# A change to a kernel

A Trainium2 kernel in Tile for eight cores. Each change is traced through the code before it is run; then its result is given, and at the end why.

## The inputs

From the reference program:

~~~python
kernel_name = 'mk_rec_standalone_d1_rec_r8_ec5f32'
_drawn_inputs = setup_float32
def setup_float32(seed: int=0):
    np.random.seed(seed)
    _w = jnp.asarray
    def _rec_inputs():
        import jax
        import jax.numpy as jnp
        _rk = jax.random.key(0)
        r_x0 = jax.random.bernoulli(jax.random.fold_in(_rk, 1), 1e-05, (1024, 12500)).astype(jnp.float32)
        r_x1 = jax.random.bernoulli(jax.random.fold_in(_rk, 2), 2e-05, (1024, 6250)).astype(jnp.float32)
        r_x2 = jax.random.bernoulli(jax.random.fold_in(_rk, 3), 5e-05, (1024, 2500)).astype(jnp.float32)
        r_x3 = jax.random.bernoulli(jax.random.fold_in(_rk, 4), 0.0001, (1024, 1250)).astype(jnp.float32)
        r_x4 = jax.random.bernoulli(jax.random.fold_in(_rk, 5), 0.0002, (1024, 625)).astype(jnp.float32)
        r_x5 = jax.random.bernoulli(jax.random.fold_in(_rk, 6), 0.0005, (1024, 250)).astype(jnp.float32)
        r_x6 = jax.random.bernoulli(jax.random.fold_in(_rk, 7), 0.001, (1024, 1000)).astype(jnp.float32)
        r_x7 = jax.random.bernoulli(jax.random.fold_in(_rk, 8), 0.002, (1024, 500)).astype(jnp.float32)
        r_x8 = jax.random.bernoulli(jax.random.fold_in(_rk, 9), 0.005, (1024, 200)).astype(jnp.float32)
        r_x9 = jax.random.bernoulli(jax.random.fold_in(_rk, 10), 0.01, (1024, 100)).astype(jnp.float32)
        return (r_x0, r_x1, r_x2, r_x3, r_x4, r_x5, r_x6, r_x7, r_x8, r_x9)
    r_x0, r_x1, r_x2, r_x3, r_x4, r_x5, r_x6, r_x7, r_x8, r_x9 = _rec_inputs()
    def _L0_rec_setup():
        import jax, jax.numpy as jnp
        import numpy as np
        VOCABS = [12500, 6250, 2500, 1250, 625, 250, 1000, 500, 200, 100]
        BATCH = 1024
        EMB_DIM = 64
        key = jax.random.key(0)
        inp = {}
        for i, v in enumerate(VOCABS):
            key, k_idx, k_w = jax.random.split(key, 3)
            idx = jax.random.randint(k_idx, (BATCH,), 0, v)
            inp[f'x{i}'] = jax.nn.one_hot(idx, v, dtype=jnp.float32)
            inp[f'w{i}'] = jax.random.normal(k_w, (v, EMB_DIM), dtype=jnp.float32) * 0.05
        return inp
    _L0_rec_all = _L0_rec_setup()
    _L0_rec_in = {k: v for k, v in _L0_rec_all.items() if k in ('w0', 'w1', 'w2', 'w3', 'w4', 'w5', 'w6', 'w7', 'w8', 'w9')}
    del _L0_rec_all
    return {'r_x0': r_x0, 'r_x1': r_x1, 'r_x2': r_x2, 'r_x3': r_x3, 'r_x4': r_x4, 'r_x5': r_x5, 'r_x6': r_x6, 'r_x7': r_x7, 'r_x8': r_x8, 'r_x9': r_x9, 'L0_rec_w0': _L0_rec_in['w0'], 'L0_rec_w1': _L0_rec_in['w1'], 'L0_rec_w2': _L0_rec_in['w2'], 'L0_rec_w3': _L0_rec_in['w3'], 'L0_rec_w4': _L0_rec_in['w4'], 'L0_rec_w5': _L0_rec_in['w5'], 'L0_rec_w6': _L0_rec_in['w6'], 'L0_rec_w7': _L0_rec_in['w7'], 'L0_rec_w8': _L0_rec_in['w8'], 'L0_rec_w9': _L0_rec_in['w9']}
def setup_float32(seed=0):
    import zlib
    import numpy as np
    out = dict(_drawn_inputs(seed))
    spreads = {}
    factors = {}
    for name, (base, spread) in spreads.items():
        noise = np.random.default_rng([zlib.crc32(name.encode()), seed]).standard_normal(out[name].shape)
        drawn = base * np.exp(spread * noise) if base else spread * noise
        out[name] = jnp.asarray(drawn.astype(out[name].dtype))
    for name, factor in factors.items():
        out[name] = (out[name] * factor).astype(out[name].dtype)
    return out
def setup_inputs():
    return {k: jnp.asarray(v).astype(jnp.bfloat16) for k, v in setup_float32(0).items()}
~~~

## The kernel

This version passes the check below. Lines that stand in the diff are not repeated here, as marked.

~~~python
import math
import numpy as np
from concourse import bass, mybir
from concourse.libnrt import PhysicalAddress, get_dma_mask_from_physical, logical_to_physical_core_id
BF = mybir.dt.bfloat16
F32 = mybir.dt.float32
U32 = mybir.dt.uint32
ET = mybir.EngineType
ACTF = mybir.ActivationFunctionType
ALU = mybir.AluOpType
V = [12500, 6250, 2500, 1250, 625, 250, 1000, 500, 200, 100]
NH = 8
XW = 896
NXT = 4
NPS = 3
ROLE = [0, 6, 7, 1, 2, 3, 4, 5]
END = 1000
def input_shard_spec():
    return {}
class Part:
    def __init__(self, table, off, g0, starts, width, lo=0, hi=None):
        self.t, self.off, self.g0, self.starts, self.width = table, off, g0, starts, width
        self.lo, self.hi = lo, hi
def plan(role):
    if role == 0:
        segs = [(0, 5), (320, 5), (640, 1)]
        parts = [(0, 0, 0, [9940 + 640 * g for g in range(4)], 640), (9, 640, 0, [0, 25, 50, 75], 25)]
    elif role <= 5:
        segs = [(0, 4), (256, 4), (512, 5)]
        base, wd, t = {1: (0, 828, 0), 2: (3312, 828, 0), 3: (6624, 829, 0), 4: (0, 782, 1), 5: (3122, 782, 1)}[role]
        parts = [(t, 0, 0, [base + wd * g for g in range(4)], wd)]
    elif role == 6:
        segs = [(0, 5), (320, 5), (640, 4)]
        parts = [
            (2, 0, 0, [0, 625, 1250, 1875], 625),
            (7, 640, 0, [0, 248], 256),
            (8, 640, 2, [0], 256),
        ]
    else:
        segs = [(0, 5), (320, 5), (640, 4)]
        parts = [
            (3, 0, 0, [0, 310, 620, 930], 320),
            (4, 320, 0, [0, 310], 320),
            (5, 320, 2, [0], 256),
            (6, 640, 0, [0, 248, 496, 744], 256),
        ]
    return segs, parts
SLOTS = {
    0: [(9, [(2, 0, 128)]), (0, [(0, 0, 128), (1, 0, 128)])],
    6: [(2, [(0, 0, 128), (1, 0, 128)]), (7, [(2, 0, 64)]), (8, [(2, 64, 32)])],
    7: [(3, [(0, 0, 128)]), (4, [(1, 0, 64)]), (5, [(1, 64, 32)]), (6, [(2, 0, 128)])],
}
SENDS = {6: [(0, 1, 192), (1, 2, 512)], 7: [(0, 4, 256)]}
def x_loads(role, h):
    segs, parts = plan(role)
    out = []
    for t, off, g0, starts, wd in parts:
        stride = starts[1] - starts[0] if len(starts) > 1 else 0
        groups = [(g0, starts, wd)]
        if h == NH - 1 and starts[-1] + wd > V[t]:
            groups = [(g0, starts[:-1], wd)] if len(starts) > 1 else []
            groups.append((g0 + len(starts) - 1, starts[-1:], V[t] - starts[-1]))
# ... lines 63 to 69 stand in the diff
                c, n = segs[cut[-1]]
                b = min(off + ww, c + 64 * n)
                out.append((cut, t, a, gg, len(ss), stride, ss[0] + a - off, b - a))
    return out
def x_pads(role, h):
    segs, _ = plan(role)
    width = segs[-1][0] + 64 * segs[-1][1]
    holes = []
    for g in range(4):
        cov = sorted((a, a + wd) for _, _, a, gg, ng, _, _, wd in x_loads(role, h) if gg <= g < gg + ng)
        at = 0
        for a, b in cov + [(width, width)]:
            if a > at:
                holes.append([g, 1, at, a])
            at = max(at, b)
    if {(a, b) for _, _, a, b in holes} and all((0, 1) and sum(1 for q in holes if q[2:] == p[2:]) == 4 for p in holes):
        return [[0, 4, a, b] for a, b in sorted({(a, b) for _, _, a, b in holes})]
    return holes
def w_plan(role):
    segs, parts = plan(role)
    loads, zeroed, masks = [], set(), {}
    for t, off, g0, starts, wd in parts:
        for si, (c, n) in enumerate(segs):
            if not (c < off + wd and off < c + 64 * n):
                continue
            run, lo = 2 * n, c - off
            d = starts[1] - starts[0] if len(starts) > 1 else 0
            full = [g for g, s in enumerate(starts) if s + lo + 32 * run <= V[t]]
            if len(starts) < 4 or len(full) < len(starts):
                zeroed.add(si)
            if full:
                loads.append((si, 32 * g0, 32 * len(full), t, starts[0] + lo, d, len(full), run))
            for g in range(len(full), len(starts)):
                first = starts[g] + lo
                rows = V[t] - first
                p = 32 * (g0 + g)
                if rows >= run:
                    loads.append((si, p, rows // run, t, first, 0, 1, run))
                if rows % run:
                    loads.append((si, p + rows // run, 1, t, first + rows // run * run, 0, 1, rows % run))
            for g in range(1, len(starts)):
                dup = max(0, min(starts[g - 1] + wd, V[t]) - starts[g] - lo)
                assert dup % run == 0
                if dup:
                    masks.setdefault(si, []).append((32 * (g0 + g), dup // run))
    return loads, zeroed, masks
def phys_of(logical, node):
    return PhysicalAddress.from_phys(logical_to_physical_core_id(logical, node, trn_type="TRN2"), node_id=node)
class Track:
    def __init__(self, engines, sems):
        self.e, self.s = engines, sems
        self.n = {k: 0 for k in engines}
        self.seen = {k: {} for k in engines}
        self.wr, self.rd = {}, {}
    def wait(self, eng, token, **kw):
        sem, val, name = token
        if self.seen[eng].get(name, 0) < val:
            self.e[eng].wait_ge(sem, val, **kw)
            self.seen[eng][name] = val
    def mark(self, key, token):
        self.wr.setdefault(key, []).append(token)
    def need(self, eng, reads, writes, strict=False):
        toks = []
        for k in reads:
            toks += self.wr.get(k, [])
        for k in writes:
            toks += [t for t in self.wr.get(k, []) + self.rd.get(k, []) if strict or t[2] != eng]
        best = {}
        for t in toks:
            if t[2] == eng == "pe":
                continue
            if t[1] > best.get(t[2], (None, 0, None))[1]:
                best[t[2]] = t
        for t in best.values():
            self.wait(eng, t)
    def op(self, eng, fn, reads=(), writes=(), more=False):
        self.need(eng, reads, writes)
        inst = fn()
        self.n[eng] += 1
        inst.then_inc(self.s[eng], 1)
        tok = (self.s[eng], self.n[eng], eng)
        for k in writes:
            if more:
                self.wr.setdefault(k, []).append(tok)
            else:
                self.wr[k] = [tok]
                self.rd[k] = []
        for k in reads:
            self.rd.setdefault(k, []).append(tok)
        return tok
    def close(self):
        for k, e in self.e.items():
            left = END - self.n[k]
            assert left > 0
            e.drain().then_inc(self.s[k], left)
def kernel(tc, ins, outs):
    nc = tc.nc
    xs = [ins[f"r_x{i}"] for i in range(10)]
    ws = [ins[f"L0_rec_w{i}"] for i in range(10)]
    out = outs[0]
    eye_dram = nc.inline_tensor(np.eye(128).astype(mybir.dt.np(BF)), name="eyes")
    def dram(t, offset, pattern):
        return bass.AP(t.tensor if hasattr(t, "tensor") else t, offset, pattern)
    import contextlib
    with contextlib.ExitStack() as st:
        pool = st.enter_context(tc.sbuf_pool(name="sb", bufs=1))
        pps = st.enter_context(tc.psum_pool(name="pps", bufs=1))
        x = [pool.tile([128, 4 * XW], BF, name=f"x{h}") for h in range(NH)]
        w = pool.tile([128, 14 * 128], BF, name="w")
        wm = pool.tile([128, 3 * 640], BF, name="wm")
        msk = pool.tile([128, 4], F32, name="msk")
        dummy = pool.tile([128, 256], BF, name="dummy")
        w2 = pool.tile([128, 14 * 128], BF, name="wsq")
        xt = [pool.tile([128, 14 * 128], F32, name=f"xt{i}") for i in range(NXT)]
        x2 = [pool.tile([128, 14 * 256], BF, name=f"xsq{i}") for i in range(NXT)]
        eye = pool.tile([128, 128], BF, name="eye")
# ... lines 186 to 191 stand in the diff
        E = {"sp": nc.sync, "act": nc.scalar, "pool": nc.gpsimd, "dve": nc.vector, "pe": nc.tensor}
        S = {k: tc.alloc_semaphore(f"s_{k}", fresh=True) for k in E}
        sx = {(h, s): tc.alloc_semaphore(f"sx{h}_{s}", fresh=True) for h in range(NH) for s in range(3)}
        sw = [tc.alloc_semaphore(f"sw{s}", fresh=True) for s in range(3)]
        swp = [tc.alloc_semaphore(f"swp{s}", fresh=True) for s in range(3)]
# ... lines 197 to 202 stand in the diff
            for arm in nc.switch_core_id(engines=list(E.values()), n=256):
                rank = arm.logical % 8
                role = ROLE[rank]
                T = Track(E, S)
                segs, _ = plan(role)
                ns = len(segs)
                j0s = [sum(n for _, n in segs[:i]) for i in range(ns)]
                slots = SLOTS.get(role, [(None, [(i, 0, 128) for i in range(ns)])])
                nsl = len(slots)
                masked = {}
                for i, (_, chunks) in enumerate(slots):
                    if chunks[0][2] < 128:
                        masked[i] = 640 * len(masked)
                loads, zeroed, masks = w_plan(role)
                wcount = [[0, 0, 0], [0, 0, 0]]
                def wcols(si, rows):
                    a = j0s[si] * 128
                    return slice(a, a + rows * 64)
                for si in sorted(zeroed):
                    sl = wcols(si, 2 * segs[si][1])
                    T.op("pool", lambda: nc.gpsimd.memset(w[:, sl].bitcast(U32), 0), writes=[("w", si)])
                def load_w(l, eng):
                    si, p0, np_, t, row, d, ng, rows = l
                    T.need(eng, [], [("w", si)] if si in zeroed else [], strict=True)
                    T.e[eng].dma_start(
                        out=w[p0 : p0 + np_, wcols(si, rows)],
# ... lines 229 to 235 stand in the diff
                def pad(h, eng):
                    for g, ng, a, b in x_pads(role, h):
                        p0, np_ = 32 * g, 32 * ng
                        if a % 2:
                            v = x[h][:].rearrange("p (k c) -> p k c", k=4)[p0 : p0 + np_, :, a : a + 1]
                            T.op(eng, lambda: T.e[eng].memset(v, 0.0), writes=[("xp", h)], more=True)
                            a += 1
                        if b > a:
                            v = x[h][:].bitcast(U32).rearrange("p (k c) -> p k c", k=4)[p0 : p0 + np_, :, a // 2 : b // 2]
                            T.op(eng, lambda: T.e[eng].memset(v, 0), writes=[("xp", h)], more=True)
                order = []
                def load_x(h):
                    T.need("sp", [("xp", h)], [])
                    x3 = x[h][:].rearrange("p (k c) -> p k c", k=4)
                    loads_h = x_loads(role, h)
                    for first in sorted({cut[0] for cut, *_ in loads_h}):
                        if len(order) >= ahead:
                            T.wait("sp", order[-ahead])
                        sem, name, n = sx[h, first], f"sx{h}_{first}", 0
                        for cut, t, a, g0, ng, d, c, wd in loads_h:
                            if cut[0] == first:
                                nc.sync.dma_start(
                                    out=x3[32 * g0 : 32 * (g0 + ng), :, a : a + wd],
                                    in_=dram(xs[t], h * 128 * V[t] + c, [[d, ng], [V[t], 128], [1, wd]]),
                                ).then_inc(sem, 16)
                                n += 16
                                segs_here = cut
                        order.append((sem, n, name))
                        for s in segs_here:
                            T.wr[("x", h, s)] = [order[-1]] + T.wr.get(("xp", h), [])
                T.op("dve", lambda: nc.vector.memset(dummy[:].bitcast(U32), 0), writes=["dummy"])
                def warm():
                    for i in range(15):
                        m = nc.tensor.matmul(red[:, 0:256], lhsT=dummy[:, 0:128], rhs=dummy[:], start=True, stop=True)
                    return m
                T.op("pe", warm, reads=["dummy"], writes=["r0"])
                pad(0, "dve")
                pad(1, "dve")
                if masks:
                    T.op("dve", lambda: nc.vector.memset(msk[:], 1.0), writes=["msk"])
                    T.need("dve", ["msk"], [])
                    for si, drops in masks.items():
                        for p0, np_ in drops:
                            T.op("dve", lambda: nc.vector.memset(msk[p0 : p0 + np_, si : si + 1], 0.0), writes=["msk"], more=True)
                if masked:
                    T.op("pool", lambda: nc.gpsimd.memset(wm[:].bitcast(U32), 0), writes=["wm"])
                    T.wait("pool", (S["pool"], T.n["pool"], "pool"))
                for h in range(NH):
# ... lines 284 to 297 stand in the diff
                    T.op("dve", lambda: nc.vector.memset(w[0:1, wcols(0, 6)], 0.0), writes=[("w", 0)], more=True)
                for si in range(ns):
                    sl = wcols(si, 2 * segs[si][1])
                    m = dict(scale=msk[:, si : si + 1]) if si in masks else {}
                    T.op("act", lambda: nc.scalar.activation(out=w2[:, sl], in_=w[:, sl], func=ACTF.Square, **m), reads=[("w", si), "msk"], writes=[("w2", si)])
                def mask_mul(o, si, p0, np_):
                    i = w[p0 : p0 + np_, wcols(si, 2 * segs[si][1])]
                    if si in masks:
                        return nc.vector.tensor_scalar(out=o, in0=i, scalar1=msk[p0 : p0 + np_, si : si + 1], scalar2=None, op0=ALU.mult)
                    return nc.vector.tensor_copy(out=o, in_=i)
                shared = {slots[i][1][0][0] for i in masked}
                def mask_weights(s):
                    if s in masks and s not in shared:
                        T.op("dve", lambda: mask_mul(w[:, wcols(s, 2 * segs[s][1])], s, 0, 128), reads=[("w2", s), "msk"], writes=[("w", s)], more=True)
                    for i, at in masked.items():
                        if slots[i][1][0][0] != s:
                            continue
                        ((_, p0, np_),) = slots[i][1]
                        n = 128 * segs[s][1]
                        o = wm[p0 : p0 + np_, at : at + n]
                        T.op("dve", lambda: mask_mul(o, s, p0, np_), reads=[("w", s), "msk"], writes=["wm"], more=True)
                def transpose(h, s):
                    c, n = segs[s]
                    src = x[h][:].bitcast(F32).rearrange("p (k c) -> p k c", k=4)[:, :, c // 2 : c // 2 + 32 * n]
# ... lines 322 to 337 stand in the diff
                def products(h, which):
                    p = ps[h % NPS]
                    xv = view(xt[h % NXT][:].bitcast(BF), 0)
                    for s in which:
                        for i, (_, pieces) in enumerate(slots):
                            if s not in [q[0] for q in pieces]:
                                continue
                            o = p[:, 512 - 64 * (nsl - i) : 512 - 64 * (nsl - i) + 64]
                            total = sum(2 * segs[q][1] for q, _, _ in pieces)
                            def go():
                                at = started.get((h, i), 0)
                                for j in range(j0s[s], j0s[s] + segs[s][1]):
                                    for par in range(2):
                                        c = (j - j0s[s] if i in masked else j) * 128 + par * 64
                                        m = nc.tensor.matmul(
                                            o,
                                            lhsT=xv[:, j, :, par],
                                            rhs=wm[:, masked[i] + c : masked[i] + c + 64] if i in masked else w[:, c : c + 64],
                                            start=at == 0,
                                            stop=at == total - 1,
                                        )
                                        at += 1
                                started[h, i] = at
                                return m
                            T.op(
                                "pe", go, reads=[("xt", h % NXT, s), "wm" if i in masked else ("w", s)],
                                writes=[("ps", h % NPS)], more=any(k[0] == h for k in started),
                            )
                def squares(h, order):
# ... lines 367 to 377 stand in the diff
                                        lhsT=xv[:, j, :, par],
                                        rhs=w2[:, j * 128 + par * 64 : j * 128 + par * 64 + 64],
                                        start=at == 0,
                                        stop=at == total - 1,
                                    )
                                    at += 1
# ... lines 384 to 400 stand in the diff
                def ndma(r):
# ... lines 402 to 524 stand in the diff
~~~

## The check

Each version is built for the chip and then run in the instruction-level simulator with its race detector on. The run must end, and the outputs must be finite and agree with the reference within bounds. A version can fail by a data race, a semaphore race, a deadlock, NaN or inf, wrong values, a read of memory that it has not written, or a refusal by the build. The simulator fills memory that was never written with NaN and refuses most reads of bytes that still belong to an earlier tile. Tile gives a tile its slot at its first write; tiles of one tag take their slots in the order in which the code first writes them, while other ready work may be reordered; a deadlock over slots is found when the kernel is built.

## Change 1, to the kernel above

~~~diff
--- before.py
+++ after.py
@@ -63,7 +63,7 @@
         for gg, ss, ww in groups:
             mine = [i for i, (c, n) in enumerate(segs) if c < off + ww and off < c + 64 * n]
             cuts = [[i] for i in mine]
-            if role == 6 and 0 < h < NH - 1:
+            if role == 6 and 0 < h < NH - 2:
                 cuts = [mine]
             for cut in cuts:
                 a = max(off, segs[cut[0]][0])
@@ -186,6 +186,7 @@
         raw = [pool.tile([128, 384], BF, name=f"raw{b}") for b in range(NH)]
         stg = [pool.tile([128, 896], BF, name=f"stg{b}") for b in range(NH)]
         ot = [pool.tile([128, 704], BF, name=f"ot{b}") for b in range(NH)]
+        fin = pool.tile([128, 64], BF, name="fin")
         tq = [pool.tile([128, 192], F32, name=f"tq{i}") for i in range(2)]
         ps = [pps.tile([128, 1024], F32, name=f"ps{i}") for i in range(NPS)]
         red = pps.tile([128, 1024], F32, name="red")
@@ -197,6 +198,8 @@
         se = tc.alloc_semaphore("se", fresh=True)
         ssend = tc.alloc_semaphore("ssend", fresh=True)
         srecv = [tc.alloc_semaphore(f"srecv{b}", fresh=True) for b in range(NH)]
+        srece = tc.alloc_semaphore("srece", fresh=True)
+        srecq = tc.alloc_semaphore("srecq", fresh=True)
         everything = [t[:] for t in [*x, w, wm, msk, dummy, w2, *xt, *x2, eye, *raw, *stg, *tq, *ps, red]]
         done = {(S[k], END): list(everything) for k in E}
         with tc.tile_critical(name="all", done=done):
@@ -229,7 +232,7 @@
                         in_=dram(ws[t], row * 64, [[d * 64, ng], [rows * 64, np_ // ng], [1, rows * 64]]),
                     ).then_inc((swp if eng == "pool" else sw)[si], 16)
                     wcount[eng == "pool"][si] += 16
-                split = (len(loads) + 2) // 2 if role >= 6 else len(loads)
+                split = (len(loads) + 2) // 2 if role >= 6 else 2 if role == 0 else len(loads)
                 for l in loads[:split]:
                     load_w(l, "act")
                 ahead = 4
@@ -284,14 +287,14 @@
                     if h > 1:
                         pad(h, "pool" if role >= 6 and h % 2 == 0 else "dve")
                     load_x(h)
+                    if h == 3 and rank == 0:
+                        nc.sync.dma_start(out=eye[:], in_=eye_dram[:, :]).then_inc(se, 16)
+                        T.wr["eye"] = [(se, 16, "se")]
                     if h == 0:
                         for l in loads[split:]:
                             load_w(l, "pool")
                 if role >= 6:
                     T.wait("pool", (S["pool"], T.n["pool"], "pool"))
-                if rank == 0:
-                    nc.scalar.dma_start(out=eye[:], in_=eye_dram[:, :]).then_inc(se, 16)
-                    T.wr["eye"] = [(se, 16, "se")]
                 for si in range(ns):
                     T.wr[("w", si)] = [(sw[si], wcount[0][si], f"sw{si}"), (swp[si], wcount[1][si], f"swp{si}")]
                 if role == 5:
@@ -322,16 +325,18 @@
                     src = src.rearrange("p k (r j) -> p j k r", r=32)
                     dst = xt[h % NXT][:, j0s[s] * 128 : (j0s[s] + n) * 128]
                     T.op("dve", lambda: nc.vector.transpose(out=dst, in_=src), reads=[("x", h, s)], writes=[("xt", h % NXT, s)])
-                def square(h, s, eng, a, b, part):
-                    lo = j0s[s] * 256
-                    o = x2[h % NXT][:, lo + a : lo + b]
-                    i = xt[h % NXT][:].bitcast(BF)[:, lo + a : lo + b]
+                def square(h, s, eng, a, b):
+                    if b <= a:
+                        return
+                    js = range(j0s[s] + a, j0s[s] + b)
+                    o = x2[h % NXT][:, js[0] * 256 : js[-1] * 256 + 256]
+                    i = xt[h % NXT][:].bitcast(BF)[:, js[0] * 256 : js[-1] * 256 + 256]
                     fn = {
                         "act": lambda: nc.scalar.activation(out=o, in_=i, func=ACTF.Square),
                         "dve": lambda: nc.vector.tensor_tensor(out=o, in0=i, in1=i, op=ALU.mult),
                         "pool": lambda: nc.gpsimd.tensor_tensor(out=o, in0=i, in1=i, op=ALU.mult),
                     }[eng]
-                    T.op(eng, fn, reads=[("xt", h % NXT, s)], writes=[("x2", h % NXT, s, part)])
+                    T.op(eng, fn, reads=[("xt", h % NXT, s)], writes=[("x2", h % NXT, j) for j in js])
                 def view(t, s):
                     return t.rearrange("p (j r two) -> p j r two", two=2, r=128)
                 started = {}
@@ -367,11 +372,15 @@
                     p = ps[h % NPS]
                     xv = view(x2[h % NXT][:], 0)
                     total = sum(2 * n for _, n in segs)
+                    assert sum(2 * (b - a) for _, a, b in order) == total
                     at = 0
-                    for s in order:
+                    for s, a, b in order:
+                        if b <= a:
+                            continue
+                        js = range(j0s[s] + a, j0s[s] + b)
                         def go():
                             nonlocal at
-                            for j in range(j0s[s], j0s[s] + segs[s][1]):
+                            for j in js:
                                 for par in range(2):
                                     m = nc.tensor.matmul(
                                         p[:, 512:576],
@@ -384,17 +393,20 @@
                             return m
                         T.op(
                             "pe", go,
-                            reads=[("x2", h % NXT, s, q) for q in range(2)] + [("w2", s)],
-                            writes=[("ps", h % NPS)], more=True,
+                            reads=[("x2", h % NXT, j) for j in js] + [("w2", s)],
+                            writes=[("psq", h % NPS)], more=at > 0,
                         )
                 def finish_step(h):
                     n = 64 * (nsl + 1)
                     src = ps[h % NPS][:, 576 - n : 576]
                     if rank == 0:
                         T.op("act", lambda: nc.scalar.activation(out=ot[h][:, 640:704], in_=src[:, 0:64], func=ACTF.Copy), reads=[("ps", h % NPS)], writes=[("o9", h)])
-                        T.op("act", lambda: nc.scalar.activation(out=stg[h][:, 0:128], in_=src[:, 64:192], func=ACTF.Copy), reads=[("ps", h % NPS)], writes=[("stg", h)])
+                        T.op("act", lambda: nc.scalar.activation(out=stg[h][:, 0:128], in_=src[:, 64:192], func=ACTF.Copy), reads=[("ps", h % NPS), ("psq", h % NPS)], writes=[("stg", h)])
+                    elif role >= 6 and h == NH - 1:
+                        T.op("dve", lambda: nc.vector.tensor_copy(out=raw[h][:, 0 : n - 64], in_=src[:, 0 : n - 64]), reads=[("ps", h % NPS)], writes=[("raw", h)])
+                        T.op("act", lambda: nc.scalar.activation(out=raw[h][:, n - 64 : n], in_=src[:, n - 64 : n], func=ACTF.Copy), reads=[("psq", h % NPS)], writes=[("rawq", h)])
                     else:
-                        T.op("act", lambda: nc.scalar.activation(out=raw[h][:, 0:n], in_=src, func=ACTF.Copy), reads=[("ps", h % NPS)], writes=[("raw", h)])
+                        T.op("act", lambda: nc.scalar.activation(out=raw[h][:, 0:n], in_=src, func=ACTF.Copy), reads=[("ps", h % NPS), ("psq", h % NPS)], writes=[("raw", h)])
                 root = phys_of(arm.logical - rank, arm.node_id_4)
                 def mask_from(phys):
                     return get_dma_mask_from_physical(phys % 128, root.phys)
@@ -402,123 +414,158 @@
                     return bin(mask_from(phys_of(arm.logical - rank + r, arm.node_id_4).phys)).count("1")
                 nsent = 0
                 def send(h):
-                    nonlocal nsent
                     T.need("pool", [("raw", h)], [])
                     mask = mask_from(int(arm))
-                    def go(o, i):
+                    last = h == NH - 1
+                    def go(o, i, sem):
                         nonlocal nsent
-                        nc.gpsimd.remote_dma(o, i, srecv[h], ssend, root.pnc, root.rid, mask)
+                        nc.gpsimd.remote_dma(o, i, sem, ssend, root.pnc, root.rid, mask)
                         nsent += bin(mask).count("1")
                     if role < 6:
-                        go(stg[h][:, role * 128 : role * 128 + 128], raw[h][:, 0:128])
+                        go(stg[h][:, role * 128 : role * 128 + 128], raw[h][:, 0:128], srecv[h])
                     else:
                         for s0, n, col in SENDS[role]:
-                            go(ot[h][:, col : col + 64 * n], raw[h][:, 64 * s0 : 64 * (s0 + n)])
+                            go(ot[h][:, col : col + 64 * n], raw[h][:, 64 * s0 : 64 * (s0 + n)], srece if last else srecv[h])
                         q = 768 + 64 * (role - 6)
-                        go(stg[h][:, q : q + 64], raw[h][:, 64 * nsl : 64 * nsl + 64])
-                def reduce_block(b):
+                        T.need("pool", [("rawq", h)], [])
+                        go(stg[h][:, q : q + 64], raw[h][:, 64 * nsl : 64 * nsl + 64], srecq if last else srecv[h])
+                def add(o, srcs, start, stop):
+                    for i, m in enumerate(srcs):
+                        r = nc.tensor.matmul(o, lhsT=eye[:], rhs=m, start=start and i == 0, stop=stop and i == len(srcs) - 1)
+                    return r
+                def arrived(sem, total, tiles):
+                    nc.tensor.wait_ge(sem, total, synchronizes=[nc.tensor.lower_ap(t) for t in tiles])
+                def parts_of(b):
                     sg, o = stg[b], ot[b]
-                    final = b == NH - 1
-                    keys = ["r0", "r1"] if final else [f"r{b % 2}"]
-                    T.need("pe", [("stg", b), ("o9", b), "eye"], keys)
-                    total = sum(ndma(r) * (1 + len(SENDS.get(ROLE[r], []))) for r in range(1, 8))
-                    nc.tensor.wait_ge(srecv[b], total, synchronizes=[nc.tensor.lower_ap(sg[:]), nc.tensor.lower_ap(o[:])])
-                    def acc(c0, srcs):
-                        for i, m in enumerate(srcs):
-                            r = nc.tensor.matmul(red[:, c0 : c0 + m.shape[-1]], lhsT=eye[:], rhs=m, start=i == 0, stop=i == len(srcs) - 1)
-                        return r
                     tab = [o[:, 192 + 64 * i : 256 + 64 * i] for i in range(8)]
                     both = [sg[:, 128 * r : 128 * r + 128] for r in range(6)]
+                    return tab, both, [sg[:, 768:832], sg[:, 832:896]]
+                def bank(b):
+                    t, c, before = {
+                        4: (ps[2], 0, [("ps", 2), ("psq", 2)]),
+                        5: (ps[2], 512, [("ps", 2), ("psq", 2)]),
+                        6: (ps[0], 0, [("ps", 0), ("psq", 0)]),
+                    }.get(b, (red, 512 * (b % 2), [f"r{b % 2}"]))
+                    return t[:, c : c + 384], before, f"r{b % 2}" if t is red else f"late{b}"
+                def reduce_block(b):
+                    R, before, key = bank(b)
+                    tab, both, qs = parts_of(b)
+                    T.need("pe", [("stg", b), ("o9", b), "eye"], before)
+                    arrived(srecv[b], sum(ndma(r) * (1 + len(SENDS.get(ROLE[r], []))) for r in range(1, 8)), [stg[b][:], ot[b][:]])
+                    def sums():
+                        add(R[:, 0:128], both[:4], True, True)
+                        add(R[:, 128:256], both[4:], True, True)
+                        add(R[:, 256:320], tab, True, True)
+                        return add(R[:, 320:384], qs, True, True)
+                    T.op("pe", sums, writes=[key])
+                def reduce_sums(b):
+                    R, _, key = bank(b)
+                    t, o = tq[b % 2], ot[b]
+                    R = R.rearrange("p (c e) -> p c e", c=3)
+                    T.op("dve", lambda: nc.vector.tensor_reduce(out=t[:, 0:128], in_=R.rearrange("p c e -> p e c"), op=ALU.add, axis=mybir.AxisListType.X), reads=[key], writes=[("tq", b % 2)])
+                    e = T.op("act", lambda: nc.scalar.activation(out=o[:, 64:192].rearrange("p (c e) -> p c e", c=2), in_=R[:, 0:2, 0:64], func=ACTF.Copy), reads=[key], writes=[("oe", b)])
+                    T.op("act", lambda: nc.scalar.activation(out=t[:, 128:192], in_=t[:, 0:64], func=ACTF.Square, scale=math.sqrt(0.5)), reads=[("tq", b % 2)], writes=[("tq2", b % 2)])
+                    done.setdefault((S["act"], e[1]), []).append(ot[b][:])
+                def reduce_last(b):
+                    t = tq[b % 2]
+                    f = T.op("dve", lambda: nc.vector.scalar_tensor_tensor(
+                        out=ot[b][:, 0:64], in0=t[:, 64:128], scalar=-0.5, in1=t[:, 128:192], op0=ALU.mult, op1=ALU.add,
+                    ), reads=[("tq2", b % 2), ("tq", b % 2)], writes=[("of", b)])
+                    done.setdefault((S["dve"], f[1]), []).append(ot[b][:])
+                def reduce_final():
+                    b = NH - 1
+                    tab, both, qs = parts_of(b)
                     own = [m[:, 0:64] for m in both]
-                    qs = [m[:, 64:128] for m in both] + [sg[:, 768:832], sg[:, 832:896]]
-                    if final:
-                        def sums():
-                            acc(0, own + tab)
-                            return acc(64, qs)
-                        def big():
-                            acc(512, own[:4])
-                            return acc(576, own[4:])
-                        T.op("pe", sums, writes=["r0"])
-                        T.op("pe", big, writes=["r1"])
-                    else:
-                        c0 = 512 * (b % 2)
-                        def sums():
-                            acc(c0, both[:4])
-                            acc(c0 + 128, both[4:])
-                            acc(c0 + 256, tab)
-                            return acc(c0 + 320, qs[6:])
-                        T.op("pe", sums, writes=keys)
-                    return lambda: reduce_rest(b, keys)
-                def reduce_rest(b, keys):
-                    t, sg, o = tq[b % 2], stg[b], ot[b]
-                    if b == NH - 1:
-                        T.op("act", lambda: nc.scalar.activation(out=t[:, 128:192], in_=red[:, 0:64], func=ACTF.Square, scale=math.sqrt(0.5)), reads=["r0"], writes=[("tq", b % 2)])
-                        f = T.op("dve", lambda: nc.vector.scalar_tensor_tensor(
-                            out=o[:, 0:64], in0=red[:, 64:128], scalar=-0.5, in1=t[:, 128:192], op0=ALU.mult, op1=ALU.add,
-                        ), reads=["r0", ("tq", b % 2)], writes=[("of", b)])
-                        e = T.op("act", lambda: nc.scalar.activation(out=o[:, 64:192], in_=red[:, 512:640], func=ACTF.Copy), reads=["r1"], writes=[("oe", b)])
-                    else:
-                        c0 = 512 * (b % 2)
-                        R = red[:, c0 : c0 + 384].rearrange("p (c e) -> p c e", c=3)
-                        T.op("dve", lambda: nc.vector.tensor_reduce(out=t[:, 0:128], in_=R.rearrange("p c e -> p e c"), op=ALU.add, axis=mybir.AxisListType.X), reads=keys, writes=[("tq", b % 2)])
-                        e = T.op("act", lambda: nc.scalar.activation(out=o[:, 64:192].rearrange("p (c e) -> p c e", c=2), in_=R[:, 0:2, 0:64], func=ACTF.Copy), reads=keys + [("tq", b % 2)], writes=[("oe", b)])
-                        T.op("dve", lambda: nc.vector.scalar_tensor_tensor(
-                            out=t[:, 128:192], in0=t[:, 0:64], scalar=0.5, in1=t[:, 0:64], op0=ALU.mult, op1=ALU.mult,
-                        ), reads=[("tq", b % 2)], writes=[("tq2", b % 2)])
-                        f = T.op("dve", lambda: nc.vector.scalar_tensor_tensor(
-                            out=o[:, 0:64], in0=t[:, 64:128], scalar=-0.5, in1=t[:, 128:192], op0=ALU.mult, op1=ALU.add,
-                        ), reads=[("tq2", b % 2)], writes=[("of", b)])
-                    done[(S["act"], e[1])] = [ot[b][:]]
-                    done[(S["dve"], f[1])] = [ot[b][:]]
-                rest = []
+                    t, o = tq[b % 2], ot[b]
+                    T.need("pe", [("stg", b), ("o9", b), "eye"], ["r0", "r1"])
+                    arrived(srecv[b], sum(ndma(r) for r in range(1, 8) if ROLE[r] < 6), [stg[b][:]])
+                    def first():
+                        add(red[:, 64:128], own[:4], True, True)
+                        add(red[:, 128:192], own[4:], True, True)
+                        add(red[:, 512:576], [m[:, 64:128] for m in both], True, False)
+                        return add(red[:, 0:64], own, True, False)
+                    T.op("pe", first, writes=["r0", "r1"])
+                    arrived(srece, sum(ndma(r) * len(SENDS[ROLE[r]]) for r in range(1, 8) if ROLE[r] >= 6), [o[:]])
+                    m = T.op("pe", lambda: add(red[:, 0:64], tab, False, True), writes=["r0"], more=True)
+                    T.op("act", lambda: nc.scalar.activation(out=t[:, 128:192], in_=red[:, 0:64], func=ACTF.Square, scale=math.sqrt(0.5)), reads=["r0"], writes=[("tq2", b % 2)])
+                    e = T.op("act", lambda: nc.scalar.activation(out=o[:, 64:192], in_=red[:, 64:192], func=ACTF.Copy), reads=["r0"], writes=[("oe", b)])
+                    done.setdefault((S["act"], e[1]), []).append(o[:])
+                    arrived(srecq, sum(ndma(r) for r in range(1, 8) if ROLE[r] >= 6), [stg[b][:]])
+                    T.op("pe", lambda: add(red[:, 512:576], qs, False, True), writes=["r1"], more=True)
+                    f = T.op("dve", lambda: nc.vector.scalar_tensor_tensor(
+                        out=fin[:], in0=red[:, 512:576], scalar=-0.5, in1=t[:, 128:192], op0=ALU.mult, op1=ALU.add,
+                    ), reads=["r1", ("tq2", b % 2)], writes=["fin"])
+                    done.setdefault((S["dve"], f[1]), []).append(fin[:])
+                waiting = []
+                runs = {}
                 for h in range(NH):
                     last = h == NH - 1
-                    cut = {0: 768, 6: 1024, 7: 1024}.get(role, 768)
-                    width = [256 * n for _, n in segs]
+                    N = [n for _, n in segs]
+                    tail = last and role >= 6
                     def prepare(s):
                         transpose(h, s)
                         if h == 0:
                             mask_weights(s)
                     prepare(0)
-                    square(h, 0, "pool", 0, min(cut, width[0]), 0)
+                    cut = {0: 3, 6: 4, 7: 4}.get(role, 3) if not tail else 3
+                    square(h, 0, "pool", 0, cut)
+                    if tail:
+                        prepare(1)
+                        prepare(2)
+                        square(h, 1, "dve", 0, 3)
+                        square(h, 2, "dve", 0, N[2])
+                        products(h, [0])
+                        squares(h - 1, runs[h - 1])
+                        products(h, [1])
+                        products(h, [2])
+                        square(h, 0, "act", cut, N[0])
+                        finish_step(h - 1)
+                        send(h - 1)
+                        square(h, 1, "act", 3, N[1])
+                        runs[h] = [(0, cut, N[0]), (0, 0, cut), (1, 0, 3), (1, 3, N[1]), (2, 0, N[2])]
+                        continue
                     prepare(1)
-                    square(h, 0, "dve", cut, width[0], 1)
-                    square(h, 1, "act", 0, width[1], 0)
+                    square(h, 0, "dve", cut, N[0])
+                    square(h, 1, "act", 0, N[1])
                     products(h, [0])
                     if h:
-                        squares(h - 1, [1, 0, 2][:ns] if ns == 3 else [1, 0])
+                        squares(h - 1, runs[h - 1])
                         finish_step(h - 1)
                         if rank:
                             send(h - 1)
+                    runs[h] = [(1, 0, N[1]), (0, 0, cut), (0, cut, N[0])]
                     if ns == 3:
                         products(h, [1])
                         prepare(2)
-                        half = width[2] // 2 if last else 0
-                        if last:
-                            square(h, 2, "dve", 0, half, 1)
-                        square(h, 2, "act", half, width[2], 0)
+                        half = N[2] // 2 if last else 0
+                        square(h, 2, "dve", 0, half)
+                        square(h, 2, "act", half, N[2])
+                        runs[h] += [(2, 0, half), (2, half, N[2])]
                     products(h, [ns - 1])
-                    while rest:
-                        rest.pop(0)()
-                    if rank == 0 and h >= 6:
-                        rest.append(reduce_block(h - 6))
-                squares(NH - 1, [1, 0, 2] if ns == 3 else [1, 0])
+                    while waiting:
+                        b = waiting.pop(0)
+                        reduce_sums(b)
+                        reduce_last(b)
+                    if rank == 0 and h >= 5:
+                        reduce_block(h - 5)
+                        waiting.append(h - 5)
+                squares(NH - 1, runs[NH - 1])
                 finish_step(NH - 1)
                 if rank:
                     send(NH - 1)
                     nc.gpsimd.wait_ge(ssend, nsent)
                 else:
-                    for b in range(2, NH):
-                        if b == NH - 1:
-                            rest.pop(0)()
-                        rest.append(reduce_block(b))
-                        if b < NH - 1:
-                            rest.pop(0)()
-                    rest.pop(0)()
+                    reduce_sums(2)
+                    for b in range(3, NH - 1):
+                        reduce_block(b)
+                        reduce_sums(b)
+                        reduce_last(b - 1)
+                    reduce_last(NH - 2)
+                    reduce_final()
                 T.close()
         for arm in tc.SwitchCoreId([ET.SP], n=256):
             if arm.logical % 8 == 0:
                 for b in range(NH):
-                    nc.sync.dma_start(
-                        out=dram(out, 128 * b * 704, [[704, 4], [4 * 704, 32], [1, 704]]), in_=ot[b][:]
-                    )
+                    for c, src in [(0, ot[b][:])] if b < NH - 1 else [(64, ot[b][:, 64:704]), (0, fin[:])]:
+                        n = src.shape[-1]
+                        nc.sync.dma_start(out=dram(out, 128 * b * 704 + c, [[704, 4], [4 * 704, 32], [1, n]]), in_=src)
~~~

### Trace

1. Hunks in order.
- `x_loads`: role 6 joins cuts only for `0 < h < NH - 2`, so h=6 uses `sx6_0..2`.
- New tile `fin` [128,64] BF (128 B per partition); new semaphores `srece`, `srecq`.
- `split`: role 0 puts two weight loads on act and the rest on pool.
- The `eye` load moves from act to sp, after `load_x(3)`.
- `square` counts in blocks j of 256 columns, keyed `("x2", slot, j)`; `squares` takes runs and writes `("psq", slot)` instead of `("ps", slot)`.
- `finish_step`: at h=7 on roles 6 and 7, DVE copies tables and ACT copies squares.
- `send`: at h=7 those roles signal `srece` and `srecq`.
- The reduction is rewritten: `bank`, `reduce_sums`, `reduce_last`, `reduce_final`; the main loop gets a `tail` branch; the output of block 7 is two DMAs.

2. Role 6, h=6. Do the split cuts have semaphores and keys? `sx` covers every (h, s). Segments 0 and 1 each become a `first`, and `for s in segs_here` records each one's token. `x_pads` reads the same coverage. Each transpose finds its own `("x", 6, s)`.

3. Role 0 weight loads. Table 0 gives one full load for segment 0 and one for segment 1. Table 9 (segment 2, run 2) gives full=[0,1] (25+64=89 fits, 50+64=114 does not), then 25 rows of partitions for g=2, then 12 and a remainder of 1 for g=3. Six loads result: two on act, four on pool. `T.need(eng, [], [("w", si)], strict=True)` makes pool wait for its own memset. `wcount[1][2]` is 64 and `wcount[0][2]` is 0; `need` ignores a zero value. The weights are awaited through `swp2`.

4. `eye`. The DMA signals `se` by 16 and `T.wr["eye"]` holds that value; `reduce_block` and `reduce_final` need "eye" on PE. The first reader is block 0, at h=5, well after the loading loop in trace order.

5. Block arithmetic. Roles 1 to 5: N=[4,4,5], cut 3, h=7 half 2, so runs are 4+3+1+2+3=13 blocks, 26 matmuls. Role 0: N=[5,5,1], runs 5+3+2+1=11; half is 0 and the empty run is skipped. Tail, N=[5,5,4]: 2+3+3+2+4=14. The assertion holds, and each run's blocks were written by `square` under those j.

6. Does splitting `ps` from `psq` lose an order? A `ps` tile is 4 KiB, two banks. Tables end at column 512 and squares use 512:576, so the keys are separate banks. The first run of `squares` has `more=False` and waits for the ACT reader of h-3; the first `products` waits likewise. Rank 0's second copy and the ordinary raw copy name both keys. At h=7, DVE reads bank 0 and ACT bank 1, so the two may overlap.

7. Tail order. PE does products(7,[0]), squares(6), products(7,[1]), products(7,[2]), squares(7). ACT does its part of segment 0, `finish_step(6)`, then its part of segment 1. `finish_step(6)` waits for squares(6), whose inputs were written at h=6. Nothing PE needs there comes later on ACT, so no cycle appears.

8. Signals at h=7. `srecv[7]` now counts roles 1 to 5 (ranks 3 to 7), one send each; `srece` counts role 6 twice and role 7 once; `srecq` each once. Sender and receiver agree. `arrived(srecv[7], ...)` names all of `stg[7]`, but `first` reads only columns 0:768; 768:896 are read after `srecq`.

9. Spare banks. Block 4 takes `ps[2]` 0:384, block 5 512:896, block 6 `ps[0]` 0:384. `before` names both keys of the tile, so PE waits for ACT's copies of h=5 and h=6. Blocks 0 to 3 alternate in `red`, and the wait on "r0" or "r1" covers the readers two blocks back.

10. `reduce_final` accumulation. In bank 0 the groups 64:128 and 128:192 are complete before `red[:, 0:64]` opens last; in bank 1 only 512:576 is opened. The Trainium skill's PSUM page says a starting matmul clears the written bits of the whole bank in its quadrants; no later start does so before `tab` and `qs` are added. ACT reads bank 0 and DVE bank 1.

11. `tq`. The Square waits for the DVE reduction by `("tq", b % 2)`; `reduce_last` waits for `tq2`. For b+2, DVE waits for ACT's read of `tq`, and ACT for DVE's read of `tq2`. The loop issues sums(3), last(2), sums(4), last(3), so last(2) precedes sums(4) on DVE.

12. Do two engines meet in one bank in `reduce_sums`? `tensor_reduce` on DVE reads all 384 columns of R with `reads=[key]`; the ACT copy reads `R[:, 0:2, 0:64]`, same bank and all quadrants, also with `reads=[key]`. The removed copy had `reads=keys + [("tq", b % 2)]`, which made ACT wait for the DVE reduction. That wait is gone; only the following Square still has it. After the loop, for b=3, PE finishes `sums` at one semaphore value and both engines are released by that value, with DVE's and ACT's next instructions being these two reads. Nothing orders them. The Trainium skill's PSUM page says ScalarE and VectorE reading one bank and quadrant at once is a collision, reads against reads included. Both are reads, so plain memory-race logic alone would not object; the bank rule does.

13. Outputs. `fin` is written by DVE and registered in `done`; columns 64:704 of `ot[7]` follow the ACT copy, which follows `srece` through PE. Columns 0:64 of `ot[7]` are unwritten and not read. The row offset 64 with 640 columns and offset 0 with 64 fill the 704-column row.

14. Weighing. The counts, keys and accumulation groups close. The one open place is step 12: the dropped `("tq", b % 2)` lets DVE and ACT read the same PSUM bank at once, most surely for blocks 3 to 6. A bank conflict is the likeliest failure. The remaining doubt is whether two reads are reported; if they are not, the version should pass.

Verdict before the run: it fails with a data race (chance of passing: 46 in 100).

### Result

The version failed with a data race.

~~~text
concourse.bass_interp.WorkerRaceCondition: Worker process crashed during simulation: 1 (exit code 1)
Worker 1 raised bass_rust.PsumBankConflict: PSUM bank conflict (core 0): Activation READ(red_152) and the earlier DVE READ(red_152) both use PSUM bank 6, partitions 0-31, and nothing orders them: the earlier instruction is DVE instruction #46 and engine Activation is only synchronized with DVE instructions through #45. Two engines may not access one 2048-byte PSUM bank within the same 32-partition quadrant at the same time, reads included and whether or not their bytes overlap (here partitions 0-127 on DVE and 0-127 on Activation): the bank is one single-ported RAM per partition and the hardwa [cut]
Prior Instruction I-3716 : DVE TensorReduce wait:S[s_pe]>=40 out=[dt.float32@tq0_147_set:[[192, 128], [1, 128]]] in=[dt.float32@red_152_set:[[1024, 128], [1, 128], [128, 3]]] op=AluOpType.add axis=AxisListType.X  update:S[s_dve]++1 layer=timed_kernel
Current Instruction I-3717 : ACT Activation out=[dt.bfloat16@ot0_138_set+64:[[704, 128], [1, 128]]] in=[dt.float32@red_152_set:[[1024, 128], [128, 2], [1, 64]], 0, 1, 0] func=ActivationFunctionType.Copy  update:S[s_act]++1 layer=timed_kernel
Prior Instruction Traceback:
File "kernel.py", line 547, in kernel
reduce_sums(b)
File "kernel.py", line 465, in reduce_sums
T.op("dve", lambda: nc.vector.tensor_reduce(out=t[:, 0:128], in_=R.rearrange("p c e -> p e c"), op=ALU.add, axis=mybir.AxisListType.X), reads=[key], writes=[("tq", b % 2)])
~~~

## Trying a fix

Step 12 found it, though the first pair is block 0's, not block 3's. The message, cut at its end, names DVE instruction #46 (I-3716) and Activation I-3717, both reading `red_152` in bank 6; `ot0_138` identifies b=0. The copy lacks `("tq", b % 2)`.

~~~diff
--- before.py
+++ after.py
@@ -464,5 +464,5 @@
                     R = R.rearrange("p (c e) -> p c e", c=3)
                     T.op("dve", lambda: nc.vector.tensor_reduce(out=t[:, 0:128], in_=R.rearrange("p c e -> p e c"), op=ALU.add, axis=mybir.AxisListType.X), reads=[key], writes=[("tq", b % 2)])
-                    e = T.op("act", lambda: nc.scalar.activation(out=o[:, 64:192].rearrange("p (c e) -> p c e", c=2), in_=R[:, 0:2, 0:64], func=ACTF.Copy), reads=[key], writes=[("oe", b)])
+                    e = T.op("act", lambda: nc.scalar.activation(out=o[:, 64:192].rearrange("p (c e) -> p c e", c=2), in_=R[:, 0:2, 0:64], func=ACTF.Copy), reads=[key, ("tq", b % 2)], writes=[("oe", b)])
                     T.op("act", lambda: nc.scalar.activation(out=t[:, 128:192], in_=t[:, 0:64], func=ACTF.Square, scale=math.sqrt(0.5)), reads=[("tq", b % 2)], writes=[("tq2", b % 2)])
                     done.setdefault((S["act"], e[1]), []).append(ot[b][:])
~~~

The copy now waits for the DVE reduction, whose completion ends its read of the bank, for every block through `reduce_sums`. The reduction waits for nothing later on ACT, so no cycle arises, and no count or tile grows. `reduce_final` and the last copies of roles 6 and 7 keep the engines in separate banks. The doubt left is a fault in the new remote signals at h=7, which the early stop may have hidden. Chance of passing: 85 in 100.

The patched version failed with a data race.

~~~text
concourse.bass_interp.WorkerRaceCondition: Worker process crashed during simulation: 1 (exit code 1)
Worker 1 raised bass_rust.RaceCondition: Single-core race (core 0)
WRITE(tq1_148) without proper synchronization with prior op READ(tq1_148) which is DVE instruction #53, but this WRITE is only synchronized with DVE instructions through #52.
Prior Instruction I-3817 : DVE TensorScalarPtr wait:S[s_dve]>=52 out=[dt.bfloat16@ot1_139_set:[[704, 128], [1, 64]]] in=[dt.float32@tq1_148_set+64:[[192, 128], [1, 64]], -0.5, dt.float32@tq1_148_set+128:[[192, 128], [1, 64]]] op0=AluOpType.mult reverse0=False op1=AluOpType.add reverse1=False apply_transpose=False is_tensor_scalar_addr=False is_scalar_tensor_tensor=True is_tensor_tensor_scan=False negate_second_output=False  update:S[s_dve]++1 layer=timed_kernel
[cut]
~~~

### A second try, on top of the first

The bank fault of the first try is gone; another that it hid shows. The current instruction is cut off. Block 0's reduction and last op are DVE #46 and #47, h=7 gives #48 to #51, then `reduce_sums(1)` is #52 and `reduce_last(1)` #53, the named read of `tq1_148`. `reduce_sums(2)` is #54 on `tq[0]`; #55, block 3's `tensor_reduce`, rewrites `tq[1]`. DVE's last wait on itself was for 52, and `T.op` drops same-engine tokens of written keys. The change set this off by moving both products off DVE's own chain: the removed `tq2` product waited for each block's reduction. Blocks 4 to 6 have the same gap. A strict wait before the reduction covers them all without touching `Track` for others.

~~~diff
--- before.py
+++ after.py
@@ -463,4 +463,5 @@
                     t, o = tq[b % 2], ot[b]
                     R = R.rearrange("p (c e) -> p c e", c=3)
+                    T.need("dve", [], [("tq", b % 2)], strict=True)
                     T.op("dve", lambda: nc.vector.tensor_reduce(out=t[:, 0:128], in_=R.rearrange("p c e -> p e c"), op=ALU.add, axis=mybir.AxisListType.X), reads=[key], writes=[("tq", b % 2)])
                     e = T.op("act", lambda: nc.scalar.activation(out=o[:, 64:192].rearrange("p (c e) -> p c e", c=2), in_=R[:, 0:2, 0:64], func=ACTF.Copy), reads=[key, ("tq", b % 2)], writes=[("oe", b)])
~~~

`reduce_last` reads `("tq", b % 2)`, so its token stands in that key's reader list. The strict need makes DVE wait for it, at 53 before block 3, and likewise for blocks 4 to 6. Each awaited op precedes the wait on DVE, so no deadlock follows, and no count changes. ACT's Square already waits for the DVE reader through `tq2`. What remains is a fault in the final block's remote signals, not reached so far. Chance of passing: 84 in 100.

The patched version passed the check.

The pass confirms both added orders, though not on a chip. The patch cures both faults and gives up the overlap of the two bank reads and, from block 3 on, the reduction's start before the older `reduce_last` completes; the rest of the change stays. Try 2's "moving both products off DVE's own chain" is wrong: one product moved to ACT. `reduce_last` still waits for its own reduction, but for blocks 2 to 5 now comes after the next `reduce_sums`.

## Why change 1 failed

The first fault falls under the Trainium skill's PSUM page: two engines may not be in one bank and 32-partition quadrant at once, reads included. In the passing kernel `reads=keys + [("tq", b % 2)]` held the ACT copy behind the DVE reduction.

The second fault falls under another rule: the detector also wants a wait where DVE rewrites bytes that an earlier DVE instruction reads, and `T.op` gives none for a written key. Before the change each block's DVE chain ran to its end before the next block's. The `tq2` product of block b+1 waited for that block's own reduction, which comes after the last op of block b, so the reduction of block b+2 was already safe.

The change moved that product to ACT and, from block 3 on, issued `reduce_sums(b)` ahead of `reduce_last(b - 1)`. Blocks 2 and 3 thus reduce back to back with no DVE wait on itself after `reduce_last(1)`.

A chip is exposed to the first fault too: that page reports error 1004 and mostly wrong data for a ScalarE read colliding with a VectorE read. How often these two would overlap was not run, nor whether a chip would meet the second fault.

The trace in hindsight. Step 12 decided the first result: it quoted the removed `("tq", b % 2)` and applied the read-against-read bank rule. Step 14's doubt is settled: two reads are reported. Recounted: six role 0 loads with `wcount[1][2]` at 64; 13, 11 and 14 blocks; `srecv[7]` from ranks 3 to 7. Step 14 leaned on "blocks 3 to 6", while the first message names block 0, in the main loop; the gap stood in blocks 0 to 6. Its "one open place" did not hold either. Step 11 looked at the waits between DVE and ACT on `tq` and took DVE's program order as enough between `reduce_last(2)` and `reduce_sums(4)`. The second run reported the same pattern at `tq1`, and the patched version needed a wait there.

To carry over. When a rewrite splits or reorders readers of a PSUM result, check every dropped entry in a `reads=` list: a key that looks like a needless data dependency may be the only thing keeping ScalarE and VectorE out of one bank at the same time. When it moves or reorders instructions of one engine, check too which of them waited on that engine itself, since a later rewrite of a shared tile may have relied on that wait.
